# A change to a kernel

A Trainium2 kernel in raw Bass. Each change is traced through the code before it is run; then its result is given, and at the end why.

## The inputs

The reference program's inputs, by name, type and shape:

~~~text
x: float32 [8, 256, 256]
ctx_1024: float32 [8, 77, 256]
L0_attn_mem: float32 [64, 256]
L0_attn_wq: float32 [256, 256]
L0_attn_wk: float32 [256, 256]
L0_attn_wv: float32 [256, 256]
L0_attn_wo: float32 [256, 256]
L0_attn_w1: float32 [1024, 256]
L0_attn_b1: float32 [1024]
L0_attn_w2: float32 [256, 1024]
L0_attn_b2: float32 [256]
L0_attn_lin1: float32 [256, 256]
L0_attn_lin2: float32 [256, 256]
L0_attn_alpha: float32 []
L0_attn_theta: float32 []
L0_xattn_Wq: float32 [256, 256]
L0_xattn_bq: float32 [256]
L0_xattn_Wk: float32 [256, 256]
L0_xattn_bk: float32 [256]
L0_xattn_Wv: float32 [256, 256]
L0_xattn_bv: float32 [256]
L0_xattn_Wo: float32 [256, 256]
L0_xattn_bo: float32 [256]
L0_ffn_router_w: float32 [256, 8]
L0_ffn_router_b: float32 [8]
L0_ffn_routed_w1: float32 [8, 256, 128]
L0_ffn_routed_w3: float32 [8, 256, 128]
L0_ffn_routed_w2: float32 [8, 128, 256]
L0_ffn_shared_w1: float32 [2, 256, 128]
L0_ffn_shared_w3: float32 [2, 256, 128]
L0_ffn_shared_w2: float32 [2, 128, 256]
L1_attn_q_proj: float32 [16, 256, 16]
L1_attn_k_proj: float32 [16, 256, 16]
L1_attn_v_proj: float32 [16, 256, 16]
L1_attn_q_bias: float32 [16, 1, 16]
L1_attn_k_bias: float32 [16, 1, 16]
L1_attn_v_bias: float32 [16, 1, 16]
L1_attn_ln1_g: float32 [256]
L1_attn_ln1_b: float32 [256]
L1_attn_ln2_g: float32 [256]
L1_attn_ln2_b: float32 [256]
L1_attn_ff1_w: float32 [256, 512]
L1_attn_ff1_b: float32 [512]
L1_attn_ff2_w: float32 [512, 256]
L1_attn_ff2_b: float32 [256]
L1_xattn_Wq1: float32 [16, 256, 16]
L1_xattn_bq1: float32 [16, 16]
L1_xattn_Wk1: float32 [16, 256, 16]
L1_xattn_bk1: float32 [16, 16]
L1_xattn_Wv1: float32 [16, 256, 16]
L1_xattn_bv1: float32 [16, 16]
L1_xattn_Wo1: float32 [256, 256]
L1_xattn_bo1: float32 [256]
L1_xattn_Wq2: float32 [16, 256, 16]
L1_xattn_bq2: float32 [16, 16]
L1_xattn_Wk2: float32 [16, 256, 16]
L1_xattn_bk2: float32 [16, 16]
L1_xattn_Wv2: float32 [16, 256, 16]
L1_xattn_bv2: float32 [16, 16]
L1_xattn_Wo2: float32 [256, 256]
L1_xattn_bo2: float32 [256]
L1_ffn_kernel: bfloat16 [256, 256]
L1_ffn_input_scale: float32 [1]
L1_ffn_kernel_scale: float32 [1]
L1_ffn_bias: bfloat16 [256]
L2_attn_w_qkv: float32 [192, 256]
L2_attn_w_out: float32 [256, 64]
L2_xattn_Wq: float32 [256, 256]
L2_xattn_bq: float32 [256]
L2_xattn_Wk: float32 [256, 256]
L2_xattn_bk: float32 [256]
L2_xattn_Wv: float32 [256, 256]
L2_xattn_bv: float32 [256]
L2_xattn_Wo: float32 [256, 256]
L2_xattn_bo: float32 [256]
L2_ffn_gamma_x: float32 [256]
L2_ffn_gamma_slot: float32 [256]
L2_ffn_slot_embeds: float32 [8, 128, 256]
L2_ffn_w1: float32 [256, 1024]
L2_ffn_w2: float32 [1024, 256]
L3_attn_Wa: float32 [256, 256]
L3_attn_ba: float32 [256]
L3_attn_Wb: float32 [256, 256]
L3_attn_bb: float32 [256]
L3_attn_Wc: float32 [256, 256]
L3_attn_bc: float32 [256]
L3_attn_gamma: float32 [256]
L3_attn_beta: float32 [256]
L3_attn_h0: float32 [1, 256]
L3_xattn_fm_w: float32 [16, 16]
L3_xattn_fm_b: float32 [16]
L3_xattn_fc_w: float32 [256, 512]
L3_xattn_fc_b: float32 [256]
L3_ffn_cn_w1: float32 [256, 256]
L3_ffn_cn_b1: float32 [256]
L3_ffn_cn_w2: float32 [256, 128]
L3_ffn_cn_b2: float32 [128]
L3_ffn_cn_w3: float32 [128, 64]
L3_ffn_cn_b3: float32 [64]
L3_ffn_cn_w4: float32 [64, 1]
L3_ffn_cn_b4: float32 [1]
L3_ffn_gc_w1: float32 [256, 128]
L3_ffn_gc_b1: float32 [128]
L3_ffn_gc_w2: float32 [128, 64]
L3_ffn_gc_b2: float32 [64]
L3_ffn_gc_w3: float32 [64, 1]
L3_ffn_gc_b3: float32 [1]
L3_ffn_adaptive_range: float32 [1]
~~~

## The kernel

This version passes the check below. Parts that the changes do not touch are left out, as marked.

~~~python
from contextlib import ExitStack
import concourse.bass as bass
from concourse import mybir
F32 = mybir.dt.float32
BF16 = mybir.dt.bfloat16
U32 = mybir.dt.uint32
I32 = mybir.dt.int32
ALU = mybir.AluOpType
ACT = mybir.ActivationFunctionType
AX = mybir.AxisListType.X
P = 128
B, SEQ, D = 8, 256, 256
TILES = B * SEQ // P
SPARE = 4
KC = D // P
# ... lines 16 to 24 left out
SLOTS, E_SLOT_HID = 1024, 1024
TOPK = 32
NH1 = 64
LN_EPS = 1e-5
# ... lines 29 to 68 left out
def Bag(**things):
    return type("Bag", (), things)
def places(fields):
    at, out = 0, {}
# ... lines 73 to 76 left out
COMMON = ("done", "dve_step", "z", "zT_ps", "zT", "qkv_ps", "q", "kv", "s_ps", "s_sb", "prob", "probT_ps", "probT_a",
          "probT_v", "o_ps", "raw", "back_ps", "o", "oT_ps", "oT", "out_ps", "ctx")
class SignalPool:
    def __init__(self, nc, ctx):
        self.nc, self.ctx, self.sems, self.raised, self.own = nc, ctx, {}, {}, {}
    def called(self, stage, name):
        if name in COMMON:
            return name
        own = self.own.setdefault(stage, {})
        return own.setdefault(name, f"of_stage_{len(own)}")
    def lanes(self, name, n):
        sems = self.sems.setdefault(name, [])
        while len(sems) < n:
# ... lines 90 to 92 left out
class Signals:
    def __init__(self, pool, stage, trips, lanes, ahead=(), **per):
        self.stage, self.trips, self.lanes, self.per = stage, trips, lanes, per
        at = {n: pool.called(stage, n) for n in per}
        self.sems = {n: pool.lanes(at[n], lanes) for n in per}
        self.before = [(sem, value) for n in ("done", "zT") if n in pool.sems
                       for sem, value in zip(pool.sems[n], pool.raised[n]) if value]
        self.base = {n: list(pool.raised[at[n]]) for n in per}
        for n, k in per.items():
            for lane in range(lanes):
                pool.raised[at[n]][lane] += trips * k + (n in ahead)
        self.ends = [pool.raised["done"][lane] for lane in (0, 1)]
    def up(self, name, lane=0):
        return self.sems[name][lane], 1
    def at(self, name, lane, trip, n):
        k = self.per[name]
        assert n <= k, (self.stage, name, n, k)
        return self.sems[name][lane], trip * k + (self.base[name][lane] + n)
class Chain:
    def __init__(self, eng, sig, lane, trip, name="dve_step"):
        self.eng, self.sig, self.lane, self.trip, self.name, self.n = eng, sig, lane, trip, name, 0
    def link(self, ins):
        self.n += 1
        ins.then_inc(*self.sig.up(self.name, self.lane))
        self.eng.wait_ge(*self.sig.at(self.name, self.lane, self.trip, self.n))
    def close(self):
        assert self.n == self.sig.per[self.name], (self.sig.stage, self.n)
# ... lines 120 to 122 left out
class Carve:
    def __init__(self, tensor, size):
        self.tensor, self.size, self.at = tensor, size, 0
    def take(self, *shape, dt=None):
        n = 1
        for s in shape:
            n *= s
        words = n if dt is None else (n + 1) // 2
        ap = self.tensor[:, self.at:self.at + words]
        self.at += words
        assert self.at <= self.size, (self.at, self.size)
        if dt is not None:
            ap = ap.bitcast(dt)
        if len(shape) == 2:
            ap = ap.rearrange("p (a b) -> p a b", a=shape[0])
        if len(shape) == 3:
            ap = ap.rearrange("p (a b c) -> p a b c", a=shape[0], b=shape[1])
        return ap
def enter(k, eng, sig):
    for sem, value in sig.before:
        eng.wait_ge(sem, value)
    sem, value = k.loaded[sig.stage]
    if value:
        eng.wait_ge(sem, value)
def hold(k, eng, name):
    eng.sem_inc(k.held[name], 1)
# ... lines 149 to 154 left out
def w_of(k, stage, name, rows=None):
    at, n = k.pack[stage][name]
# ... lines 157 to 159 left out
    at, n = k.rows[stage][name]
    return k.rowslot[stage][0:1, at:at + n]
def spread_of(k, stage, name):
    at, n = k.spread[stage][name]
    return k.slot[stage][:, at:at + n]
def col_of(k, name, c=0, parts=P):
    at, _ = k.colpos[name]
    return k.cols[0:parts, at + c:at + c + 1]
# ... lines 168 to 171 left out
    at, n = k.maskpos[name]
    return k.masks[:, at:at + n]
RSQRT_STEPS = 10
RSQRT_GUESS = float(0x5F3759DF)
def rsqrt(k, link, y, v, t):
    dve = k.nc.vector
    link(dve.tensor_scalar(y.bitcast(I32), v.bitcast(I32), -0.5, RSQRT_GUESS, ALU.mult, ALU.add))
    for _ in range(3):
        link(dve.scalar_tensor_tensor(t, y, -0.5, y, ALU.mult, ALU.mult))
        link(dve.tensor_tensor(t, t, v, ALU.mult))
        link(dve.scalar_tensor_tensor(y, t, 1.5, y, ALU.add, ALU.mult))
def layernorm(k, ch, src, dst, st):
    v = k.nc.vector
    for t in (0, 1):
        ins = v.bn_stats(st[:, 6 * t:6 * t + 6], src[:, t, :])
    ch.link(ins)
    hold(k, ch.eng, "vector")
    for t in (0, 1):
        ins = v.bn_aggr(st[:, 12 + 2 * t:14 + 2 * t], st[:, 6 * t:6 * t + 6])
    ch.link(ins)
    ch.link(v.tensor_scalar(st[:, 16:18], st[:, 13:16:2], LN_EPS, None, ALU.add))
    rsqrt(k, ch.link, st[:, 18:20], st[:, 16:18], st[:, 20:22])
    for t in (0, 1):
# ... lines 195 to 205 stand in the diff
    hold(k, dve, "vector")
    for t in (0, 1):
        k.nc.vector.bn_stats(k.stats[:, bass.ds((tile + t) * 6, 6)], k.xs[:, bass.ds(tile + t, 1), :].squeeze(1))
def norms_vector(k, dve, s):
    v = k.nc.vector
    ch = Chain(dve, s.sig, 0, 0)
    hold(k, dve, "vector")
    of = lambda t: k.stats[:, 6 * (SPARE + t):6 * (SPARE + t + 1)]
    for t in range(TILES - s.fresh, TILES):
        ins = v.bn_stats(of(t), k.xs[:, SPARE + t, :])
    if s.fresh:
        ch.link(ins)
    else:
        dve.wait_ge(*s.ready)
    hold(k, dve, "vector")
    for t in range(TILES):
        ins = v.bn_aggr(k.norm[:, t, :], of(t))
# ... lines 223 to 228 stand in the diff
    norm, rstd = k.norm[:, tiles, :], k.rstd[:, tiles]
    for t in (0, 1):
        ins = k.nc.vector.tensor_scalar(dst[:, t, :], x[:, t, :], norm[:, t, 0:1], rstd[:, t:t + 1], ALU.subtract,
                                        ALU.mult)
    return ins
def ln_vector(k, dve, sig, lane, trip, buf):
    dve.wait_ge(*sig.at("done", lane, trip, 0))
    hold(k, dve, "vector")
    ln_apply(k, trip, lane, 2, buf.z).then_inc(*sig.up("z", lane))
def transpose_z_tensor(k, pe, sig, lane, trip, src, out):
    for c in range(KC):
        for t in (0, 1):
            ins = k.nc.tensor.transpose(out[:, (2 * c + t) * P:(2 * c + t + 1) * P], src[:, t, c * P:(c + 1) * P],
                                        k.ident[:, :])
    return ins
# ... lines 244 to 246 left out
        ins = k.nc.tensor.matmul(out, lhsT, rhs, start=start and i == 0, stop=i == n - 1)
    if row is not None:
        ins = k.nc.tensor.matmul(out, k.ones[0:1, 0:out.shape[0]], row, start=False, stop=True)
    return ins
def proj_feature(k, out, w, src, cols, n):
    return products(k, out, [(w[:, c, cols:cols + n], src[:, c, :]) for c in range(KC)])
def proj_token(k, out, src, t, w, row=None, kc=KC):
    return products(k, out, [(src[:, c, t:t + P], w[:, c, :]) for c in range(kc)], row)
def zT_tensor(k, pe, sig, trip, bufs, at=1):
    for lane, buf in enumerate(bufs):
        pe.wait_ge(*sig.at("z", lane, trip, 1))
        transpose_z_tensor(k, pe, sig, lane, trip, buf.z, bank(k, lane, at)).then_inc(*sig.up("zT_ps", lane))
def zT_scalar(k, act, sig, trip, bufs, at=1):
    for lane, buf in enumerate(bufs):
        act.wait_ge(*sig.at("zT_ps", lane, trip, 1))
        k.nc.scalar.activation(buf.zT.rearrange("p c t -> p (c t)"), bank(k, lane, at), ACT.Copy)\
            .then_inc(*sig.up("zT", lane))
def lane_buffers(k, lanes=2):
    c = Carve(k.arena, k.arena_size)
    bufs = []
    for _ in range(lanes):
        bufs.append(Bag(z=c.take(2, D), zT=c.take(KC, SEQ), st=c.take(22)))
    return c, bufs
LO, HI = 0, 4
def narrow(p, causal, w="", wide=False):
    return Bag(p=p, causal=causal, rounds=3 if causal else 2, nk=P if causal else CTX, w=w, wide=wide,
               vw=PAD if wide else VW, scale=1.0 / 16.0 if wide else 0.25)
def step(a, n, at):
    return Bag(a=a, n=n, at=at % 2)
# ... lines 276 to 281 left out
def narrow_buffers(c, st, causal, zs=1):
    keys = 2 * (SEQ if causal else CTX)
    return Bag(stage=st, z=[c.take(2, D) for _ in range(zs)], zT=c.take(KC, SEQ), qT=[c.take(KC, SEQ) for _ in (0, 1)],
               kT=[c.take(KC, keys) for _ in (0, 1)], v=[c.take(1 + causal, H, VW) for _ in (0, 1)],
               m=c.take(2, 4, 4), rest=c.take(2, 4, 4), parts=c.take(2, 4, PAD, dt=BF16), mT=c.take(SEQ, dt=BF16),
               prob=c.take(4, 4 * SEQ), prob1=c.take(4, 512 * causal), raw=c.take(4, SEQ), rec=c.take(2, H),
               o=c.take(2, D))
def keys_of(s, u):
    return s.kT[u.at][:, :, 0:2 * (SEQ if u.a.causal else CTX)]
def after(eng, s, u, name, i=1):
    if u is not None:
        eng.wait_ge(*s.sig.at(u.a.p + name, 0, u.n, i))
# ... lines 294 to 335 left out
def pair_tops_vector(k, dve, s, u, r):
    src = k.ps[:, HI:HI + 4, :]
    if not u.a.causal:
        out, src = s.m[:, r], src[:, :, 0:4 * CTX].rearrange("p i (j f) -> p i j f", j=4)
    elif r == 0:
        out, src = s.m[:, 0], src.rearrange("p i (j f) -> p i j f", j=4)
    else:
        out, src = s.m[:, 1, :, 2 * r - 2:2 * r], src.rearrange("p i (j f) -> p i j f", j=2)
    after(dve, s, u, "s_ps", r + 1)
    k.nc.vector.tensor_reduce(out, src, AX, ALU.max).then_inc(*s.sig.up(u.a.p + "top"))
def split_tops_vector(k, dve, s, u):
    v = k.nc.vector
    part = lambda i: s.parts[:, :, :, i:12:3]
# ... lines 349 to 357 left out
def turn_tops_tensor(k, pe, s, u, b, at=0):
# ... lines 359 to 361 left out
        ins = k.nc.tensor.transpose(out[:, t * P:(t + 1) * P], s.parts[:, t].rearrange("p i r -> p (i r)"),
                                    k.identb[:, :])
    ins.then_inc(*s.sig.up(u.a.p + "mT_ps"))
def turn_tops_scalar(k, act, s, u, b, at=0):
    after(act, s, u, "mT_ps")
    k.nc.scalar.activation(s.mT, k.ps[:, b, at:at + P].bitcast(BF16), ACT.Copy).then_inc(*s.sig.up(u.a.p + "mT"))
# ... lines 368 to 387 left out
    every, later, first, second = slice(0, SEQ), slice(P, SEQ), slice(0, P), slice(P, SEQ)
    if not u.a.causal:
        ins = turned_pair(k, s, u, r, every, slice(0, CTX), 0, True)
# ... lines 391 to 398 left out
        ins = turned_pair(k, s, u, r - 1, every, first, 0, False)
# ... lines 400 to 415 left out
        at = j % 2 * SEQ
# ... lines 417 to 451 left out
def flat(tile):
    return tile.rearrange("p c t -> p (c t)")
# ... lines 454 to 478 left out
        ins = proj_feature(k, k.ps[:, b, c * SEQ:(c + 1) * SEQ], w_of(k, s.stage, "wk" + u.a.w, KC), s.zT, c * P, P)
# ... lines 480 to 487 left out
        ins = proj_token(k, k.ps[:, b, t * D:(t + 1) * D], s.zT, t * P, w_of(k, s.stage, "wv" + u.a.w, KC))
# ... lines 489 to 496 left out
        ins = proj_feature(k, k.ps[:, b, c * SEQ:(c + 1) * SEQ], w_of(k, s.stage, "wq" + u.a.w, KC), src, c * P, P)
# ... lines 498 to 501 left out
        ins = k.nc.scalar.activation(s.qT[u.at][:, c, :], k.ps[:, b, c * SEQ:(c + 1) * SEQ], ACT.Identity,
                                     bias=col_of(k, f"{s.stage}_bq{u.a.w}", c))
    ins.then_inc(*s.sig.up(u.a.p + "q"))
def turned_z_tensor(k, pe, s, u, b):
    after(pe, s, u, "z")
    turn_tensor(k, s.z[u.n % len(s.z)], k.ps[:, b, :]).then_inc(*s.sig.up(u.a.p + "zT_ps"))
def turned_z_scalar(k, act, s, u, b):
    after(act, s, u, "zT_ps")
    k.nc.scalar.activation(flat(s.zT), k.ps[:, b, :], ACT.Copy).then_inc(*s.sig.up(u.a.p + "zT"))
# ... lines 511 to 514 left out
        ins = k.nc.vector.tensor_scalar(s.z[u.n % len(s.z)][:, t % 2, :], k.xs[:, SPARE + t, :], k.norm[:, t, 0:1],
                                        k.rstd[:, t:t + 1], ALU.subtract, ALU.mult)
    ins.then_inc(*s.sig.up(u.a.p + "z"))
def token_out_tensor(k, s, src, w, b, kc=KC):
    for t in (0, 1):
        ins = proj_token(k, k.ps[:, b, t * D:(t + 1) * D], src, t * P, w, None, kc)
    return ins
def batch_stats_vector(k, dve, s, n):
# ... lines 523 to 525 left out
        ins = k.nc.vector.bn_stats(k.stats[:, 6 * (SPARE + t):6 * (SPARE + t + 1)], k.xs[:, SPARE + t, :])
    ins.then_inc(*s.sig.up("stats"))
# ... lines 528 to 544 left out
    at = lambda i: steps[i] if 0 <= i < len(steps) else None
# ... lines 546 to 549 left out
    s.oT, s.norms = c.take(KC, SEQ), norms_plan(k, st)
    a = narrow("", False)
    s.steps = [step(a, n, n) for n in range(B)]
    s.sig = Signals(k.signals, st, B, 1, z=1, zT_ps=1, zT=1, oT_ps=1, oT=1, out_ps=1, biased=1, done=1, stats=1,
                    **narrow_signals(a))
    k.stats_ready[st] = s.sig.at("stats", 0, B - 1, 1)
    return s
def L2_xattn_tensor(k, pe, s):
    enter(k, pe, s.sig)
    first = s.steps[0]
# ... lines 560 to 563 left out
    for p in range(B + 1):
        now, last, older, soon, _ = neighbours(s.steps, p)
        if now:
# ... lines 567 to 572 stand in the diff
            pair_scores_tensor(k, pe, s, now, last, 1)
        if soon:
            after(pe, s, older, "done")
# ... lines 576 to 581 stand in the diff
            turned_scores_tensor(k, pe, s, now, 0)
        if last:
            after(pe, s, last, "o")
            after(pe, s, soon, "kv")
            turn_tensor(k, s.o, k.ps[:, 2, :]).then_inc(*s.sig.up("oT_ps"))
        if soon:
# ... lines 588 to 596 stand in the diff
    enter(k, act, s.sig)
    turned_z_scalar(k, act, s, s.steps[0], 3)
    query_scalar(k, act, s, s.steps[0], 3)
    for p in range(B + 1):
# ... lines 601 to 606 stand in the diff
            turn_tops_scalar(k, act, s, now, 3)
            turned_probs_scalar(k, act, s, now, 0)
        if last:
            after(act, s, last, "oT_ps")
            k.nc.scalar.activation(flat(s.oT), k.ps[:, 2, :], ACT.Copy).then_inc(*s.sig.up("oT"))
        if soon:
# ... lines 613 to 618 stand in the diff
    constants_vector(k, s)
    norms_vector(k, dve, s.norms)
# ... lines 621 to 623 left out
    for p in range(B + 1):
        now, last, _, soon, later = neighbours(s.steps, p)
# ... lines 626 to 630 left out
            context_kv_vector(k, dve, s, soon, 2)
        if last:
# ... lines 633 to 638 stand in the diff
    enter(k, pool, s.sig)
    for n in range(B):
# ... lines 641 to 679 left out
    return Bag(st=c.take(2, 6), mv=c.take(2, 2), var=c.take(2), rstd=c.take(2), t=c.take(2), z=c.take(2, D),
               zb=c.take(KC, SEQ, dt=BF16), u=c.take(KC * SEQ), power=c.take(KC * SEQ), near=c.take(KC * SEQ),
               q=c.take(KC, SEQ, dt=BF16), y=c.take(2, D, dt=BF16), kernel=c.take(KC, D, dt=BF16), scale=c.take(1),
               **{n: c.take(2) for n in ("r", "rh", "rl", "sh", "sl", "e", "part", "r1", "r2")})
def fp8_times(s):
    cross = [u for u in s.steps if not u.a.causal]
    last = len(s.steps)
# ... lines 687 to 705 left out
def fp8_turn_scalar(k, act, s, u):
    experts(act, s, u, "zT_ps")
    k.nc.scalar.activation(flat(s.f.zb), k.ps[:, 3, :], ACT.Copy).then_inc(*s.sig.up("f_zT"))
# ... lines 709 to 714 left out
        ins = proj_token(k, k.ps[:, 2, t * D:(t + 1) * D], s.f.q, t * P, s.f.kernel)
# ... lines 716 to 721 left out
def fp8_done_vector(k, dve, s, u):
    v, f, x = k.nc.vector, s.f, x_at(k, u.n)
    experts(dve, s, u, "out_ps")
    v.tensor_scalar(flat(f.y), k.ps[:, 2, :], f.scale, None, ALU.mult).then_inc(*s.sig.up("f_scaled"))
# ... lines 726 to 737 left out
    st = "L1_xattn"
    c = Carve(k.arena, k.arena_size)
    s = narrow_buffers(c, st, True)
    s.oT, s.hT, s.norms = c.take(KC, SEQ), [c.take(KC, SEQ) for _ in (0, 1)], norms_plan(k, st)
# ... lines 742 to 744 left out
    s.steps = [step(kind, n, p) for p, (kind, n) in enumerate(order)]
    s.sig = Signals(k.signals, st, B, 1, oT_ps=1, oT=1, hT_ps=1, hT=1, c_oT_ps=1, c_oT=1, out_ps=1, biased=1, c_done=1,
                    done=1, stats=1, **narrow_signals(a), **narrow_signals(b), **fp8_signals())
    s.ready = Signals(k.signals, st, 1, 1, f_prep=27, f_kernel=1)
    k.stats_ready["L1_ffn"] = s.sig.at("stats", 0, B - 1, 1)
    return s
def L1_xattn_tensor(k, pe, s):
    enter(k, pe, s.sig)
    first = s.steps[0]
# ... lines 754 to 758 left out
    for p in range(len(s.steps) + 2):
        now, last, older, soon, _ = neighbours(s.steps, p)
# ... lines 761 to 770 left out
        if older and older.a.causal:
            pe.wait_ge(*s.sig.at("hT", 0, older.n, 1))
# ... lines 773 to 794 left out
        elif soon:
# ... lines 796 to 799 left out
            pe.wait_ge(*s.sig.at("hT", 0, soon.n, 1))
# ... lines 801 to 823 left out
def L1_xattn_scalar(k, act, s):
# ... lines 825 to 828 left out
    for p in range(len(s.steps) + 2):
# ... lines 830 to 847 left out
        if last and last.a.causal:
# ... lines 849 to 852 left out
            ins.then_inc(*s.sig.up("hT"))
# ... lines 854 to 857 left out
def L1_xattn_vector(k, dve, s):
# ... lines 859 to 867 left out
    prep = Chain(dve, s.ready, 0, 0, "f_prep")
# ... lines 869 to 959 left out
def left_scalar(k, act, s, u, t):
    after(act, s, u, "s_ps", t + 1)
    k.nc.scalar.activation(s.left[t], k.ps[:, HI:HI + 4, 0:4 * CTX], ACT.Copy).then_inc(*s.sig.up("x_left"))
# ... lines 963 to 1004 left out
def context_kv_scalar(k, act, s, u, b, first):
    after(act, s, u, "kv_ps")
    if first:
        src = cut(k.ps[:, b, 0:2 * P], chunk=KC)
        for c in range(KC):
            for ab in (0, 1):
                ins = k.nc.scalar.activation(s.kT[u.at][:, c, ab * CTX:(ab + 1) * CTX], src[:, c, 0:CTX], ACT.Identity,
                                             scale=col_of(k, "halves", ab), bias=s.kb[:, c, ab:ab + 1])
# ... lines 1013 to 1069 left out
def L0_selected_tensor(k, pe, s):
# ... lines 1071 to 1081 left out
    pe.wait_ge(*k.loaded["L0_ffn"])
# ... lines 1083 to 1141 left out
def expert_gated_scalar(k, act, s, u, j):
# ... lines 1143 to 1147 left out
    else:
        for e in (0, 1):
            ins = k.nc.scalar.activation(f.h3[i][:, e * EH:(e + 1) * EH], h[:, e * EH:(e + 1) * EH], ACT.Copy,
                                         scale=f.gate[:, t, 2 * g + e:2 * g + e + 1])
# ... lines 1152 to 1631 left out
def group_prob_scalar(k, act, s, n, g):
# ... lines 1633 to 1637 left out
    k.nc.scalar.activation(s.prob[at % PROBS], k.ps[:, base:base + 3, :].rearrange("p b f -> p (b f)"), ACT.Exp,
                           scale=NH1 ** -0.5).then_inc(*s.sig.up("prob"))
# ... lines 1640 to 1918 left out
SC = SLOTS // P
SH_HALF = SLOTS // 2
# ... lines 1921 to 2084 left out
def window_oT_scalar(k, act, s, u):
# ... lines 2086 to 2088 left out
    dst = s.oT.rearrange("p c (t q) -> p c t q", t=2)[:, :, 0:tiles, 0:u.rows]
# ... lines 2090 to 2207 left out
def grad_eT_scalar(k, act, s, g):
    late(act, g, "eT_ps")
    k.nc.scalar.activation(s.eT[g.i][:, :, 0:g.rows], cut(k.ps[:, 5 + 2 * g.i, 0:KC * P], c=KC)[:, :, 0:g.rows],
                           ACT.Copy).then_inc(*g.sig.up("eT"))
# ... lines 2212 to 2306 left out
def L0_attn_tensor(k, pe, s):
# ... lines 2308 to 2366 left out
    pe.wait_ge(*s.gg.at("summed", 0, TILES - 1, 1))
# ... lines 2368 to 2370 left out
    k.nc.tensor.matmul(k.ps[:, 1, 0:D], s.ones, s.e_sum, start=True, stop=True).then_inc(*s.update.up("db_ps"))
# ... lines 2372 to 2389 left out
def L0_attn_scalar(k, act, s):
# ... lines 2391 to 2426 left out
    for n in range(B + 1):
        last = n - 1 if n else None
        for i in range(4):
# ... lines 2430 to 2433 left out
            if i == 1:
                act.wait_ge(*s.memory.at("swaT_ps", 0, last, 1))
                k.nc.scalar.activation(flat(s.swaT), k.ps[:, 0, :], ACT.Copy).then_inc(*s.memory.up("swaT"))
            if i == 2:
# ... lines 2438 to 2442 left out
                k.nc.scalar.activation(flat(s.omT), k.ps[:, 0, :], ACT.Copy).then_inc(*s.memory.up("omT"))
# ... lines 2444 to 2465 left out
def L0_attn_vector(k, dve, s, x_loaded, const_loaded, n_const):
# ... lines 2467 to 2488 left out
    dve.wait_ge(*k.loaded["L0_attn"])
# ... lines 2490 to 2551 left out
def L0_attn_gpsimd(k, pool, s):
    pool.wait_ge(*s.setup.at("ready", 0, 0, 1))
    grad_sums_gpsimd(k, pool, s, tile_of(s, None))
    for t in range(TILES):
# ... lines 2556 to 2559 left out
        k.nc.gpsimd.tensor_tensor(s.g1, s.g1, s.swa_all[:, 2 * n:2 * n + 2, :], ALU.mult).then_inc(*s.memory.up("gated"))
        pool.wait_ge(*s.memory.at("gated", 0, n, 1))
        k.nc.gpsimd.tensor_tensor(x, x, s.g1, ALU.add).then_inc(*s.memory.up("merged"))
# ... lines 2563 to 2583 stand in the diff
                  g_z=1, g_zT_ps=1, g_zT=1, g_ab_ps=1, g_a=1, g_b=1, g_c_ps=1, g_c=1, g_o=1, g_out_ps=1,
                  g_step=34, done=1, stats=1)
# ... lines 2586 to 2599 stand in the diff
        n = 8 * half + j
        if n >= 2:
            pe.wait_ge(*s.sig.at("hid", 0, e, n - 1))
        elif n == 0:
            pe.wait_ge(*s.sig.at("slots", 0, e, 1))
# ... lines 2605 to 2609 left out
        proj_feature(k, k.ps[:, 4 + j % 2, :], w1, s.buf.slotsT[:, :, half * 512:(half + 1) * 512], j * P, P)\
# ... lines 2611 to 2624 left out
def combined_tensor(k, pe, s, e):
    for name, n in (("proc", 2), ("combT_a", 1), ("combT_v", 1)):
        pe.wait_ge(*s.sig.at(name, 0, e, n))
    for t in (0, 1):
        ins = products(k, k.ps[:, 6, t * D:(t + 1) * D],
                       [(s.buf.combT[:, n, t * P:(t + 1) * P], s.buf.out[:, n, :]) for n in range(SC)])
    ins.then_inc(*s.sig.up("out_ps"))
def slot_zT_tensor(k, pe, s, f):
    pe.wait_ge(*s.sig.at("z", 0, f, 1))
# ... lines 2634 to 2645 stand in the diff
                                    k.ident[:, :])
    return ins
def logits_turn_tensor(k, pe, s, f):
    pe.wait_ge(*s.sig.at("l", 0, f, 1))
    for t in (0, 1):
        ins = to_token_tensor(k, s.buf.l.rearrange("p (n t) -> p n t", n=SC), t)
    ins.then_inc(*s.sig.up("l_ps"))
def dispatch_turn_tensor(k, pe, s, f):
    pe.wait_ge(*s.sig.at("disp", 0, f, 1))
# ... lines 2655 to 2658 left out
def slots_tensor(k, pe, s, f):
# ... lines 2660 to 2666 left out
    ins.then_inc(*s.sig.up("slots_ps"))
def combine_turn_tensor(k, pe, s, f):
    pe.wait_ge(*s.sig.at("slots", 0, f, 1))
# ... lines 2670 to 2675 left out
def scan_z_tensor(k, pe, s, n):
    pe.wait_ge(*s.sig.at("g_z", 0, n, 1))
    turn_tensor(k, s.g.zn, k.ps[:, 7, :]).then_inc(*s.sig.up("g_zT_ps"))
# ... lines 2679 to 2691 left out
def scan_out_tensor(k, pe, s, n):
# ... lines 2693 to 2695 left out
    for t in (0, 1):
        for c in range(KC):
            ins = k.nc.tensor.transpose(k.ps[:, 4, (2 * t + c) * P:(2 * t + c + 1) * P],
# ... lines 2699 to 2725 stand in the diff
        if e is not None:
            processed_tensor(k, pe, s, e, 0, 0, 2)
# ... lines 2728 to 2750 left out
def gelu_scalar(k, act, s, e, half, first, last):
    for j in range(first, last):
# ... lines 2753 to 2755 left out
        k.nc.scalar.activation(s.buf.hT[:, j, :], k.ps[:, 4 + j % 2, :], ACT.Gelu).then_inc(*s.sig.up("hid"))
# ... lines 2757 to 2774 left out
    scan_in_scalar(k, s.g.c, 4, ACT.Identity, "L3_attn_bc").then_inc(*s.sig.up("g_c"))
def L2_ffn_scalar(k, act, s):
# ... lines 2777 to 2795 stand in the diff
            scan_z_scalar(k, act, s, n)
            scan_ab_scalar(k, act, s, n)
        if f is not None:
            act.wait_ge(*sig.at("l", 0, f, 1))
            for i in range(SC):
                ins = a(buf.ex[:, i, :], buf.l[:, i * SEQ:(i + 1) * SEQ], ACT.Exp,
                        bias=buf.m[:, i:i + 1], accum_out=buf.m[:, SC + i:SC + i + 1])
            ins.then_inc(*sig.up("ex"))
# ... lines 2804 to 2814 left out
        if f is not None:
            act.wait_ge(*sig.at("dispT_ps", 0, f, 1))
            a(buf.disp[:, 0, :], flat(k.ps[:, 0:2, :]), ACT.Copy).then_inc(*sig.up("dispT_a"))
        if e is not None:
            gelu_scalar(k, act, s, e, 1, 4, 8)
        if f is not None:
            act.wait_ge(*sig.at("slots_ps", 0, f, 1))
            for c in range(KC):
                ins = a(buf.slotsT[:, c, :], flat(k.ps[:, 2 * c:2 * c + 2, :]), ACT.Copy,
                        scale=col_of(k, "L2_ffn_gx", c))
            ins.then_inc(*sig.up("slots"))
# ... lines 2826 to 2828 left out
            a(flat(buf.combT[:, 0:SC // 2, :]), flat(k.ps[:, 0:2, :]), ACT.Copy).then_inc(*sig.up("combT_a"))
# ... lines 2830 to 2878 left out
def scan_done_vector(k, dve, s, n, ch):
# ... lines 2880 to 2883 left out
    ch.close()
    batch_stats_vector(k, dve, s, n)
# ... lines 2886 to 2905 stand in the diff
        if n is not None:
            scan = Chain(dve, sig, 0, n, "g_step")
# ... lines 2908 to 2916 stand in the diff
                .then_inc(*sig.up("disp"))
            dve.wait_ge(*sig.at("l_ps", 0, f, 1))
            v.tensor_reduce(buf.m[:, 2 * SC:2 * SC + 2], k.ps[:, 0:4, :].rearrange("p (t h) f -> p t (h f)", t=2), AX,
                            ALU.max, negate=True).then_inc(*sig.up("cmax"))
# ... lines 2921 to 2924 left out
        if f is not None:
            dve.wait_ge(*sig.at("dispT_ps", 0, f, 1))
            v.tensor_copy(buf.disp[:, 1, :], flat(k.ps[:, 2:4, :])).then_inc(*sig.up("dispT_v"))
# ... lines 2928 to 2941 left out
        if f is not None:
# ... lines 2943 to 2945 left out
            v.tensor_copy(flat(buf.combT[:, SC // 2:SC, :]), flat(k.ps[:, 2:4, :])).then_inc(*sig.up("combT_v"))
# ... lines 2947 to 2988 left out
def features_q_scalar(k, act, s, u, b):
    after(act, s, u, "q_ps")
    k.nc.scalar.activation(s.qT[u.at].rearrange("p (c f) q -> p f c q", f=2),
                           k.ps[:, b:b + 2, :].rearrange("p f (c q) -> p f c q", c=2), ACT.Exp,
                           scale=col_of(k, "sign"), bias=s.bias).then_inc(*s.sig.up("q"))
# ... lines 2994 to 2997 left out
def features_v_scalar(k, act, s, u):
# ... lines 2999 to 3001 left out
    k.nc.scalar.activation(v[:, :, HD:FW], vz, ACT.Exp, scale=-1.0).then_inc(*s.sig.up("kv"))
# ... lines 3003 to 3075 left out
def L3_xattn_scalar(k, act, s):
# ... lines 3077 to 3082 left out
    for p in range(B + 1):
        now, last, _, soon, _ = neighbours(s.steps, p)
        if last:
            pair_raw_scalar(k, act, s, last, 1)
            act.wait_ge(*s.sig.at("sum_ps", 0, last.n, 1))
            k.nc.scalar.activation(s.sums, k.ps[:, 2, 0:SEQ], ACT.Copy).then_inc(*s.sig.up("sum"))
# ... lines 3089 to 3107 left out
def L3_xattn_vector(k, dve, s):
# ... lines 3109 to 3112 left out
    v.tensor_tensor(s.bias, col_of(k, "L3_xattn_bf"), col_of(k, "sign"), ALU.mult).then_inc(*s.ready.up("zeros"))
# ... lines 3114 to 3161 left out
def duo_zT_tensor(k, pe, s, p):
# ... lines 3163 to 3170 left out
    ins.then_inc(*s.start.up("zT_ps"))
# ... lines 3172 to 3253 left out
def second_gelu_scalar(k, act, s, u):
    act.wait_ge(*s.unit.at("h2_ps", 0, u, 1))
    k.nc.scalar.activation(s.h2, k.ps[:, 2, :], ACT.Gelu, bias=col_of(k, "L3_ffn_cb2")).then_inc(*s.unit.up("h2"))
# ... lines 3257 to 3260 left out
def local_coupling_scalar(k, act, s, u):
# ... lines 3262 to 3264 left out
    k.nc.scalar.activation(s.th, k.ps[:, 4, :], ACT.Tanh, bias=s.half_b[:, 0:1], scale=0.5).then_inc(*s.unit.up("tf"))
def duo_zT_scalar(k, act, s, p):
    act.wait_ge(*s.start.at("zT_ps", 0, p, 1))
    k.nc.scalar.activation(s.oT[p][:, 0, :], k.ps[:, turn_banks(p)[0], :], ACT.Copy).then_inc(*s.start.up("zT"))
# ... lines 3269 to 3308 left out
def duo_zT_vector(k, dve, s, p):
    dve.wait_ge(*s.start.at("zT_ps", 0, p, 1))
# ... lines 3311 to 3380 left out
def build(nc, a):
    ctx = ExitStack()
    with ctx:
        sb = lambda name, shape, dt=F32: ctx.enter_context(nc.sbuf_tensor(name, shape, dt))
# ... lines 3385 to 3400 left out
        slots = [sb(f"weights_{i}", [P, slot_size[i]]) for i in (0, 1)]
# ... lines 3402 to 3424 left out
        sem = lambda name: ctx.enter_context(nc.semaphore(name))
        k.held = {e: sem("held_" + e) for e in ("vector", "gpsimd", "tensor")}
        x_loaded, const_loaded, k.mem_loaded = sem("x_loaded"), sem("const_loaded"), sem("mem_loaded")
        slot_loaded = [sem(f"weights_{i}_loaded") for i in (0, 1)]
        total = [0, 0]
        loads = {}
        for i, st in enumerate(STAGES):
            n, m, d = sizes[st]
            loads[st] = (n > 0) + (m > 0) + len(SPREAD.get(st, []))
            total[i % 2] += 16 * loads[st]
            k.loaded[st] = (slot_loaded[i % 2], total[i % 2])
# ... lines 3436 to 3440 left out
        s["L2_attn"] = width_one_plan(k)
        s["L2_xattn"] = turned_plan(k, "L2_xattn")
# ... lines 3443 to 3448 stand in the diff
        ends["L2_ffn"] = [s["L2_ffn"].sig.at("slotted", 0, B - 1, 1)]
        ends["L3_attn"] = [s["L2_ffn"].sig.at("done", 0, B - 1, 1)]
# ... lines 3451 to 3453 left out
        constants = [(k.ctxT, "ctxT"), (k.ident, "ident"), (k.identb, "identb"), (k.pick, "pick"), (k.masks, "masks"), (k.cols, "cols"),
                     (k.ones, "ones"), (k.fp8_kernel_t, "fp8_kernel")]
# ... lines 3456 to 3459 left out
        def _(sp):
            def load(st):
                i = STAGES.index(st)
                if i >= 2:
                    for sem, value in ends[STAGES[i - 2]]:
                        sp.wait_ge(sem, value)
                n, m, _ = sizes[st]
                sem, _ = k.loaded[st]
                if n:
                    sp.dma_start(k.slot[st][:, 0:n], a["w_" + st][:, :]).then_inc(sem, 16)
                if m:
                    sp.dma_start(k.rowslot[st][0:1, row_start[st]:row_start[st] + m], a["r_" + st][:, :])\
                        .then_inc(sem, 16)
                for name in SPREAD.get(st, []):
                    sp.dma_start(spread_of(k, st, name), a[st + "_" + name].unsqueeze(0).broadcast_to([P, D]))\
                        .then_inc(sem, 16)
            sp.dma_start(k.xs[:, SPARE:SPARE + TILES, :], a["x"].rearrange("t p d -> p t d")).then_inc(x_loaded, 16)
# ... lines 3477 to 3483 left out
            for tile, name in constants:
                dst = tile[:, :, :] if name == "ctxT" else tile[:, :]
                src = a[name].rearrange("(c p) t -> p c t", p=P) if name == "ctxT" else a[name][:, :]
                sp.dma_start(dst, src).then_inc(const_loaded, 16)
# ... lines 3488 to 3541 left out
def layouts(i):
# ... lines 3543 to 3655 left out
    ahead = {"self": [seen] * 4, "keyA": [seen.T, all_] * 2, "keyC": [seen.T] * 4,
# ... lines 3657 to 3672 left out
~~~

## The check

Each version is built for the chip and then run in the instruction-level simulator with its race detector on. The run must end, and the outputs must be finite and agree with the reference within bounds. A version can fail by a data race, a semaphore race, a deadlock, NaN or inf, wrong values, a read of memory that it has not written, or a refusal by the build. The simulator fills memory that was never written with NaN and refuses most reads of bytes that still belong to an earlier tile.

## Change 1, to the kernel above

~~~diff
--- before.py
+++ after.py
@@ -195,11 +195,12 @@
         ins = v.tensor_scalar(dst[:, t, :], src[:, t, :], st[:, 12 + 2 * t:13 + 2 * t], st[:, 18 + t:19 + t],
                               ALU.subtract, ALU.mult)
     return ins
-def norms_plan(k, stage):
+def norms_plan(k, stage, split=0):
     earlier = STAGES[STAGES.index(stage) - 1]
     fresh = 0 if earlier in k.stats_ready else {"L0_attn": TILES, "L3_attn": 2}.get(stage, 4)
-    return Bag(sig=Signals(k.signals, stage, 1, 1, dve_step=2 + (fresh > 0) + RSQRT_STEPS),
-               fresh=fresh, ready=k.stats_ready.get(earlier))
+    return Bag(sig=Signals(k.signals, stage, 1, 1, dve_step=2 + (fresh > 0) + RSQRT_STEPS,
+                           **({"n_step": 2 + RSQRT_STEPS} if split else {})),
+               fresh=fresh, ready=k.stats_ready.get(earlier), split=split)
 def stats_vector(k, dve, sig, lane, trip, lanes=2):
     tile = trip * (2 * lanes) + (2 * lane + SPARE - 2 * lanes)
     dve.wait_ge(*sig.at("done", lane, trip, 0))
@@ -223,6 +224,20 @@
     ch.link(ins)
     ch.link(v.tensor_scalar(k.var, k.norm[:, 0:TILES, 1:2].rearrange("p t o -> p (t o)"), LN_EPS, None, ALU.add))
     rsqrt(k, ch.link, k.rstd[:, 0:TILES], k.var, k.newton)
+    ch.close()
+def norms_part_vector(k, dve, s, part):
+    v = k.nc.vector
+    first, last = (0, s.split) if part == 0 else (s.split, TILES)
+    ch = Chain(dve, s.sig, 0, 0, "n_step" if part else "dve_step")
+    sem, value = s.ready
+    dve.wait_ge(sem, value - (TILES - last) // 2)
+    hold(k, dve, "vector")
+    for t in range(first, last):
+        ins = v.bn_aggr(k.norm[:, t, :], k.stats[:, 6 * (SPARE + t):6 * (SPARE + t + 1)])
+    ch.link(ins)
+    var = k.var[:, first:last]
+    ch.link(v.tensor_scalar(var, k.norm[:, first:last, 1:2].rearrange("p t o -> p (t o)"), LN_EPS, None, ALU.add))
+    rsqrt(k, ch.link, k.rstd[:, first:last], var, k.newton[:, first:last])
     ch.close()
 def ln_apply(k, trip, lane, lanes, dst):
     x, tiles = x_of(k, trip, lane, lanes), bass.ts(trip * lanes + lane, 2)
@@ -567,6 +582,10 @@
             pair_scores_tensor(k, pe, s, now, last, 0)
         if last:
             pair_outputs_tensor(k, pe, s, last, older, 1)
+        if not now:
+            slot_zT_tensor(k, pe, s.ahead, 0)
+        if 5 <= p <= 7:
+            pe.wait_ge(*s.ahead.prep.at("seT", 0, 0, p - 4))
         if soon:
             turned_z_tensor(k, pe, s, soon, 3)
         if now:
@@ -576,6 +595,8 @@
             context_kv_tensor(k, pe, s, soon, 2)
         if last:
             pair_back_tensor(k, pe, s, last)
+        if not now:
+            logits_tensor(k, pe, s.ahead, 0, 0, 4)
         if now:
             after(pe, s, soon, "zT")
             turn_tops_tensor(k, pe, s, now, 3)
@@ -588,9 +609,16 @@
             query_tensor(k, s, soon, s.zT, 3)
         if now:
             turned_scores_tensor(k, pe, s, now, 1)
+        if not now:
+            logits_tensor(k, pe, s.ahead, 0, 4, 6)
         if last:
             after(pe, s, last, "oT")
             token_out_tensor(k, s, s.oT, w_of(k, s.stage, "wo", KC), 2).then_inc(*s.sig.up("out_ps"))
+        if not now:
+            logits_tensor(k, pe, s.ahead, 0, 6, 8)
+        if 4 <= p <= 7:
+            after(pe, s, soon, "q")
+            embeds_tensor(k, pe, s.ahead, p - 4)
         if now:
             pair_outputs_tensor(k, pe, s, now, last, 0)
 def L2_xattn_scalar(k, act, s):
@@ -601,6 +629,8 @@
         now, last, _, soon, _ = neighbours(s.steps, p)
         if last:
             pair_raw_scalar(k, act, s, last, 1)
+        if not now:
+            slot_zT_scalar(k, act, s.ahead, 0)
         if soon:
             turned_z_scalar(k, act, s, soon, 3)
         if now:
@@ -613,6 +643,8 @@
             query_scalar(k, act, s, soon, 3)
         if now:
             turned_probs_scalar(k, act, s, now, 1)
+            if 4 <= p <= 7:
+                embeds_scalar(k, act, s.ahead, p - 4)
             pair_raw_scalar(k, act, s, now, 0)
 def L2_xattn_vector(k, dve, s):
     enter(k, dve, s.sig)
@@ -633,6 +665,12 @@
             mean_vector(k, dve, s, last)
         if later:
             turned_z_vector(k, dve, s, later, soon)
+        if 3 <= p <= 4:
+            embeds_vector(k, dve, s.ahead, p - 3)
+        if p == 2:
+            norms_part_vector(k, dve, s.ahead.norms, 0)
+        if 5 <= p <= 6:
+            first_slot_z_vector(k, dve, s.ahead, p - 5)
         if last:
             batch_done_vector(k, dve, s, last.n, 2)
 def L2_xattn_gpsimd(k, pool, s):
@@ -2563,21 +2601,20 @@
 def in_steps(n):
     return n if 0 <= n < B else None
 def slots_plan(k):
-    c, bufs = lane_buffers(k, 1)
-    buf = bufs[0]
+    c = Carve(k.arena, k.arena_size)
+    buf = Bag(hT=c.take(E_SLOT_HID // P, SH_HALF), slotsT=c.take(KC, SLOTS), out=c.take(SC, D), disp=c.take(2, SLOTS))
+    buf.z, buf.zT = c.take(2, D), c.take(KC, SEQ)
     buf.seT, buf.norm, buf.slots = c.take(KC, SLOTS), c.take(3 * SC), w_of(k, "L2_ffn", "slots", SC)
     buf.ex = c.take(SC, SEQ)
-    buf.disp = c.take(2, SLOTS)
     buf.l = c.take(2 * SLOTS)
     buf.combT = c.take(SC, SEQ)
-    buf.slotsT, buf.hT, buf.out = c.take(KC, SLOTS), c.take(E_SLOT_HID // P, SH_HALF), c.take(SC, D)
     buf.m, buf.rec = c.take(2 * SC + 4), c.take(2)
     buf.zn, buf.sq = c.take(2, D), c.take(2, D)
     g = Bag(st=c.take(2, 6), mv=c.take(2, 2), var=c.take(2), rstd=c.take(2), t=c.take(2), z=c.take(2, D), zn=c.take(2, D),
             zT=c.take(KC, SEQ), a=c.take(KC, SEQ), b=c.take(KC, SEQ), c=c.take(KC, SEQ), prod=c.take(KC, SEQ),
             sum=c.take(KC, SEQ), ones=c.take(SEQ))
-    norms = norms_plan(k, "L2_ffn")
-    prep = Signals(k.signals, "L2_ffn", 1, 1, se=1, seT_ps=1, seT=1, dve_step=k.steps["slots_prep"])
+    norms = norms_plan(k, "L2_ffn", 2)
+    prep = Signals(k.signals, "L2_ffn", 1, 1, se=1, seT_ps=4, seT=4, dve_step=k.steps["slots_prep"])
     sig = Signals(k.signals, "L2_ffn", B, 1, z=1, zT_ps=1, zT=1, lT_ps=1, ex=1, l=1, l_ps=1, cmax=1, comb=1,
                   disp=1, dispT_ps=1, dispT_a=1, dispT_v=1, slots_ps=1, slots=1, combT_ps=1, combT_a=1, combT_v=1,
                   hid_ps=16, hid=16, proc_ps=2, proc=2, out_ps=1, slotted=1, dve_step=k.steps["L2_ffn"],
@@ -2586,14 +2623,60 @@
     k.stats_ready["L3_attn"] = sig.at("stats", 0, B - 1, 1)
     return Bag(norms=norms, buf=buf, g=g, prep=prep, sig=sig)
 def rms_vector(k, ch, src, dst, squares, st, n):
+    rms_sums_vector(k, ch, src, squares, st, n)
+    return rms_scale_vector(k, ch, src, dst, st, n)
+def rms_sums_vector(k, ch, src, squares, st, n):
     v = k.nc.vector
     ch.link(v.tensor_tensor(squares, src, src, ALU.mult))
     ch.link(v.tensor_reduce(st[:, 0:n], squares, AX, ALU.add))
+def rms_scale_vector(k, ch, src, dst, st, n):
+    v = k.nc.vector
     rsqrt(k, ch.link, st[:, n:2 * n], st[:, 0:n], st[:, 2 * n:3 * n])
     ch.link(v.tensor_scalar(st[:, n:2 * n], st[:, n:2 * n], 1e12, None, ALU.min))
     for i in range(n):
         ins = v.tensor_scalar(dst[:, i, :], src[:, i, :], st[:, n + i:n + i + 1], float(D) ** 0.5, ALU.mult, ALU.mult)
     return ins
+def logits_bank(f):
+    return 4 if f == 0 else 0
+def embeds_vector(k, dve, s, part):
+    buf, v = s.buf, k.nc.vector
+    if part == 0:
+        s.embeds = Chain(dve, s.prep, 0, 0)
+        dve.wait_ge(*k.loaded["L2_ffn"])
+        v.memset(buf.m, 0.0)
+        v.memset(s.g.ones, 1.0)
+        rms_sums_vector(k, s.embeds, buf.slots, buf.ex.rearrange("p n t -> p (n t)").rearrange("p (n d) -> p n d", n=SC),
+                        buf.norm, SC)
+    else:
+        rms_scale_vector(k, s.embeds, buf.slots, buf.slots, buf.norm, SC).then_inc(*s.prep.up("se"))
+        s.embeds.close()
+def embeds_tensor(k, pe, s, i):
+    pe.wait_ge(*s.prep.at("se", 0, 0, 1))
+    c, half = i // 2, i % 2
+    for n in range(4):
+        ins = k.nc.tensor.transpose(k.ps[:, 3, n * P:(n + 1) * P], s.buf.slots[:, 4 * half + n, c * P:(c + 1) * P],
+                                    k.ident[:, :])
+    ins.then_inc(*s.prep.up("seT_ps"))
+def embeds_scalar(k, act, s, i):
+    c, half = i // 2, i % 2
+    act.wait_ge(*s.prep.at("seT_ps", 0, 0, i + 1))
+    k.nc.scalar.activation(s.buf.seT[:, c, half * 512:(half + 1) * 512], k.ps[:, 3, :], ACT.Copy,
+                           scale=col_of(k, "L2_ffn_gs", c)).then_inc(*s.prep.up("seT"))
+def first_slot_z_vector(k, dve, s, part):
+    buf = s.buf
+    if part == 0:
+        s.first = Chain(dve, s.sig, 0, 0)
+        hold(k, dve, "vector")
+        s.first.link(ln_apply(k, 0, 0, 1, buf.z))
+        rms_sums_vector(k, s.first, buf.z, buf.sq, buf.norm, 2)
+    else:
+        rms_scale_vector(k, s.first, buf.z, buf.zn, buf.norm, 2).then_inc(*s.sig.up("z"))
+def slot_zT_scalar(k, act, s, f):
+    act.wait_ge(*s.sig.at("zT_ps", 0, f, 1))
+    for c in range(KC):
+        ins = k.nc.scalar.activation(s.buf.zT[:, c, :], k.ps[:, logits_bank(f), c * SEQ:(c + 1) * SEQ], ACT.Copy,
+                                     scale=col_of(k, "L2_ffn_gx", c))
+    ins.then_inc(*s.sig.up("zT"))
 def hidden_tensor(k, pe, s, e, half, first, last):
     w1 = w_of(k, "L2_ffn", "w1", KC)
     for j in range(first, last):
@@ -2634,12 +2717,18 @@
     if f:
         pe.wait_ge(*s.sig.at("combT_a", 0, f - 1, 1))
         pe.wait_ge(*s.sig.at("combT_v", 0, f - 1, 1))
-    transpose_z_tensor(k, pe, s.sig, 0, f, s.buf.zn, k.ps[:, 0, :]).then_inc(*s.sig.up("zT_ps"))
-def logits_tensor(k, pe, s, f):
-    pe.wait_ge(*s.sig.at("zT", 0, f, 1))
-    for n in range(SC):
-        ins = proj_feature(k, k.ps[:, n // 2, n % 2 * SEQ:(n % 2 + 1) * SEQ], s.buf.seT, s.buf.zT, n * P, P)
-    ins.then_inc(*s.sig.up("lT_ps"))
+    transpose_z_tensor(k, pe, s.sig, 0, f, s.buf.zn, k.ps[:, logits_bank(f), :])\
+        .then_inc(*s.sig.up("zT_ps"))
+def logits_tensor(k, pe, s, f, first=0, last=8):
+    if first == 0:
+        pe.wait_ge(*s.sig.at("zT", 0, f, 1))
+        if f == 0:
+            pe.wait_ge(*s.prep.at("seT", 0, 0, 4))
+    for n in range(first, last):
+        ins = proj_feature(k, k.ps[:, logits_bank(f) + n // 2, n % 2 * SEQ:(n % 2 + 1) * SEQ], s.buf.seT, s.buf.zT, n * P,
+                           P)
+    if last == SC:
+        ins.then_inc(*s.sig.up("lT_ps"))
 def to_token_tensor(k, src, t):
     for n in range(SC):
         ins = k.nc.tensor.transpose(k.ps[:, 2 * t + n // 4, n % 4 * P:(n % 4 + 1) * P], src[:, n, t * P:(t + 1) * P],
@@ -2699,27 +2788,19 @@
                                         s.g.b[:, c, t * P:(t + 1) * P], k.ident[:, :])
     ins.then_inc(*s.sig.up("g_out_ps"))
 def L2_ffn_tensor(k, pe, s):
-    buf, tr = s.buf, k.nc.tensor.transpose
     enter(k, pe, s.prep)
-    pe.wait_ge(*s.prep.at("se", 0, 0, 1))
-    for n in range(SC):
-        for c in range(KC):
-            ins = tr(k.ps[:, 2 * c + n // 4, n % 4 * P:(n % 4 + 1) * P], buf.slots[:, n, c * P:(c + 1) * P],
-                     k.ident[:, :])
-    ins.then_inc(*s.prep.up("seT_ps"))
-    pe.wait_ge(*s.prep.at("seT", 0, 0, 1))
     pe.wait_ge(*k.loaded["L3_attn"])
     for step in range(B + 2):
         e, f, n = in_steps(step - 1), in_steps(step), in_steps(step - 2)
         if e is not None:
             hidden_tensor(k, pe, s, e, 0, 0, 4)
-        if f is not None:
+        if f:
             slot_zT_tensor(k, pe, s, f)
         if e is not None:
             hidden_tensor(k, pe, s, e, 0, 4, 8)
         if n is not None:
             scan_z_tensor(k, pe, s, n)
-        if f is not None:
+        if f:
             logits_tensor(k, pe, s, f)
         if n is not None:
             scan_ab_tensor(k, pe, s, n)
@@ -2777,19 +2858,12 @@
     sig, buf, a = s.sig, s.buf, k.nc.scalar.activation
     flat = lambda ap: ap.rearrange("p b f -> p (b f)")
     enter(k, act, s.prep)
-    act.wait_ge(*s.prep.at("seT_ps", 0, 0, 1))
-    for c in range(KC):
-        ins = a(buf.seT[:, c, :], flat(k.ps[:, 2 * c:2 * c + 2, :]), ACT.Copy, scale=col_of(k, "L2_ffn_gs", c))
-    ins.then_inc(*s.prep.up("seT"))
     for step in range(B + 2):
         e, f, n = in_steps(step - 1), in_steps(step), in_steps(step - 2)
         if e is not None:
             gelu_scalar(k, act, s, e, 0, 0, 4)
-        if f is not None:
-            act.wait_ge(*sig.at("zT_ps", 0, f, 1))
-            for c in range(KC):
-                ins = a(buf.zT[:, c, :], k.ps[:, 0, c * SEQ:(c + 1) * SEQ], ACT.Copy, scale=col_of(k, "L2_ffn_gx", c))
-            ins.then_inc(*sig.up("zT"))
+        if f:
+            slot_zT_scalar(k, act, s, f)
         if e is not None:
             gelu_scalar(k, act, s, e, 0, 4, 8)
         if n is not None:
@@ -2886,20 +2960,14 @@
 def L2_ffn_vector(k, dve, s):
     sig, buf, v = s.sig, s.buf, k.nc.vector
     flat = lambda ap: ap.rearrange("p b f -> p (b f)")
-    prep = Chain(dve, s.prep, 0, 0)
     enter(k, dve, s.prep)
-    norms_vector(k, dve, s.norms)
-    v.memset(buf.m, 0.0)
-    v.memset(s.g.ones, 1.0)
-    rms_vector(k, prep, buf.slots, buf.slots, buf.out, buf.norm, SC).then_inc(*s.prep.up("se"))
-    dve.wait_ge(*s.prep.at("seT", 0, 0, 1))
-    prep.close()
     for step in range(B + 2):
         e, f, n = in_steps(step - 1), in_steps(step), in_steps(step - 2)
-        if f is not None:
+        if f == 0:
+            ch = s.first
+        elif f is not None:
             ch = Chain(dve, sig, 0, f)
-            if f:
-                dve.wait_ge(*sig.at("slots_ps", 0, f - 1, 1))
+            dve.wait_ge(*sig.at("slots_ps", 0, f - 1, 1))
             hold(k, dve, "vector")
             ch.link(ln_apply(k, f, 0, 1, buf.z))
             rms_vector(k, ch, buf.z, buf.zn, buf.sq, buf.norm, 2).then_inc(*sig.up("z"))
@@ -2908,9 +2976,11 @@
             scan_z_vector(k, dve, s, n, scan)
         if f is not None:
             dve.wait_ge(*sig.at("lT_ps", 0, f, 1))
-            v.tensor_reduce(buf.m[:, 0:SC], k.ps[:, 0:4, :].rearrange("p b (c t) -> p (b c) t", c=2), AX, ALU.max,
-                            negate=True)
-            v.tensor_copy(buf.l, flat(k.ps[:, 0:4, :])).then_inc(*sig.up("l"))
+            logits = k.ps[:, logits_bank(f):logits_bank(f) + 4, :]
+            v.tensor_reduce(buf.m[:, 0:SC], logits.rearrange("p b (c t) -> p (b c) t", c=2), AX, ALU.max, negate=True)
+            v.tensor_copy(buf.l, flat(logits)).then_inc(*sig.up("l"))
+            if f == 0:
+                norms_part_vector(k, dve, s.norms, 1)
             dve.wait_ge(*sig.at("ex", 0, f, 1))
             ch.link(v.reciprocal(buf.m[:, SC:2 * SC], buf.m[:, SC:2 * SC]))
             v.tensor_tensor(buf.ex, buf.ex, buf.m[:, SC:2 * SC].unsqueeze(2).broadcast_to([P, SC, SEQ]), ALU.mult)\
@@ -3443,6 +3513,7 @@
         s["L2_ffn"] = slots_plan(k)
         s["L3_xattn"] = features_plan(k)
         s["L3_ffn"] = coupling_plan(k)
+        s["L2_xattn"].ahead = s["L2_ffn"]
         ends = {st: [(sem, value) for sem, value in zip(s[st].sig.sems["done"], s[st].sig.ends) if value]
                 for st in s if st != "L0_xattn"}
         ends["L0_ffn"] = [s["L0_xattn"].sig.at("done", 0, B - 1, 1)]
~~~

### Trace

1. Hunks in order.
 - `norms_plan` gets `split`. With a split its Signals also carry `n_step=12`.
 - `norms_part_vector` is new. It touches k.stats, k.norm, k.var, k.newton, k.rstd, the semaphore in `s.ready`, k.held["vector"], and `dve_step` or `n_step`.
 - `L2_xattn_tensor`: at p=8, `slot_zT_tensor` and `logits_tensor` for f=0 (banks 4..7). At p=5..7, a wait on `seT`. At p=4..7, `embeds_tensor` into bank 3.
 - `L2_xattn_scalar`: `embeds_scalar` at p=4..7, `slot_zT_scalar` at p=8.
 - `L2_xattn_vector`: norms part 0 at p=2, embeds parts at p=3,4, first z at p=5,6.
 - `slots_plan`: the carve order changes, `buf.st` goes, and `seT_ps=4, seT=4`.
 - `rms_vector` is split in two. `logits_bank`, `embeds_*`, `first_slot_z_vector` and `slot_zT_scalar` are added.
 - `L2_ffn_tensor/scalar/vector`: the preparation block goes, and f=0 is skipped for z, zT and logits.
 - `build`: `s["L2_xattn"].ahead = s["L2_ffn"]`.

2. Arena. Does anything of L2_ffn written during L2_xattn lie on live L2_xattn bytes? The new order starts with hT 8*512=4096, slotsT 2048, out 2048 and disp 2048 words, so z starts at word 10240. L2_xattn takes zT 512, qT 1024, prob 4*1024=4096, raw 1024, o 512 and oT 512, plus z, kT, v and small tiles. `zs`, CTX and VW stand on left-out lines. The total cannot be formed, but the four tiles put first are the ones not written until the ffn loop. No fault is shown here.

3. Chain counts. Part 0 of the norms links bn_aggr, the epsilon add and rsqrt (1+3*3=10), giving 12. `dve_step=2+0+10=12`, so it closes. Part 1 links the same 12 under `n_step`. The embeds chain links 2, then 10+1, giving 13, the same links as the old `rms_vector` call that closed on `slots_prep`. The f=0 chain keeps 1+2+11 links before z, as before.

4. Order of `dve_step`. In `slots_plan` the bases run norms, then prep, then sig. The vector engine issues norms part 0 at p=2, prep at p=3,4 and sig from p=5, which matches. `dve_step` is in COMMON and is therefore shared with L2_xattn. The printed `Signals` call of L2_xattn has no `dve_step`, apart from what `narrow_signals` adds on lines left out. Its norms use it only before the loop.

5. Norms part 0 waits `value - (TILES - last) // 2` = value-(16-2)//2 = value-7. `stats_ready` for L2_xattn is `at("stats", 0, 7, 1)` = S+8, where S is the base. The wait is S+1, met by the stats of batch 0. `batch_done_vector` for batch 0 runs at p=1, and part 0 at p=2. This closes.

6. Common names z, zT_ps and zT. Can L2_ffn raise `z` before L2_xattn has raised its eight? The vector engine raises xattn z for `later`=p+2, the last (7) at p=5. The ffn z is raised at the end of part 1 at p=6. The ffn zT_ps and zT come at p=8, after all xattn ones (`soon` ends at p=6). The bases therefore agree with the running counts.

7. Own names. Are `se`, `seT_ps` and `seT` private to L2_ffn? `called` returns, for a name outside COMMON, `own.setdefault(name, f"of_stage_{len(own)}")`, where `own` is per stage but the string holds no stage. The n-th own name of every stage is the same semaphore, since `pool.lanes(at[n], lanes)` looks it up by that string.

8. Positions for L2_xattn. Its norms Signals carry only `dve_step` (COMMON). In `s.sig`, the names z, zT_ps, zT, oT_ps, oT and out_ps are COMMON, `biased` is of_stage_0, done is COMMON, and `stats` is of_stage_1. The narrow signals follow from of_stage_2 on wherever they are not COMMON.

9. Positions for L2_ffn. `norms_plan(k, "L2_ffn", 2)` runs first and makes `n_step` of_stage_0. Prep then makes `se` of_stage_1, `seT_ps` of_stage_2 and `seT` of_stage_3. So `se` shares its semaphore with the `stats` of L2_xattn.

10. Value waited for. `self.base` is read from `pool.raised` at construction. `build` constructs L2_xattn before L2_ffn, and the former adds `trips * k` = 8 to raised for of_stage_1. Thus base(se)=S+8, and `s.prep.at("se", 0, 0, 1)` is S+9.

11. Could the wait of S+9 be met at p=4? PE reaches `embeds_tensor(k, pe, s.ahead, 0)` at p=4 and waits there. The count holds stats of batches 0,1,2 (raised at p=1,2,3), +1 from `se` at p=4, and +1 from batch 3 at the end of p=4. That is S+5. The missing four are stats of batches 4..7.

12. Where do those come from? The stats of batch 4 follow `batch_done_vector` at p=5, which belongs to the output projection `out_ps` of step 4. PE issues that at p=5, behind the blocked wait. PE also still owes `pair_outputs_tensor(k, pe, s, now, last, 0)` for step 4 and everything later. PE waits on vector stats that wait on PE. No other engine raises the semaphore far enough: ScalarE at p=4 reaches `embeds_scalar` and waits for `seT_ps`, which only the blocked PE raises.

13. Could an alias save it, with some other L2_ffn signal on of_stage_1? Only `se` of that stage has that position, and the ffn loop runs after xattn on every engine. Nothing supplies the four increments.

14. Before the change the same sharing was sound, because `se` was waited for in `L2_ffn_tensor`, when all eight stats were due without any further PE work behind the wait. The move into the xattn loop is what puts the wait ahead of its own supply. The `seT_ps` and `seT` waits at p=4..7 have the same form: their bases include eight trips of whatever L2_xattn signals sit at positions 2 and 3.

15. Remaining places. Bank 3 in `embeds_tensor`: `after(pe, s, soon, "q")` covers the query read of bank 3 for the first use, and the `seT` waits at p=5 and p=6 precede `turned_z_tensor` into bank 3, the one at p=7 `turn_tops_tensor`. The logits of f=0 in banks 4..7 follow the last score work in HI. The first bank, 4, is rewritten by logits only after `zT`. Weights: `dve.wait_ge(*k.loaded["L2_ffn"])` precedes the in-place scaling. That load waits only for L2_attn, so it does not add to the cycle.

16. Weighing. A semaphore race on of_stage_2 or of_stage_3 is possible in principle, but the PE stops before its first `seT_ps` increment. The increments of of_stage_1 by the `stats` of L2_xattn and by `se` all come from the vector queue. The hang at p=4 holds on every schedule: PE needs S+9 where at most S+5 can arrive. The forecast is a deadlock.

Verdict before the run: it deadlocks (chance of passing: 5 in 100).

### Result

The version deadlocked.

~~~text
DeadlockException: Deadlock detected!
simulate(): machine quiescent with 32 timeline(s) still parked — deadlock:
  core 0 I-12818: parked on SemWait { wait: SyncWait { sync_type: semaphore, id: 112, ant_name: Some("of_stage_1_0"), wait_mode: sem_ge_imm, wait_value: Some(42), wait_reg: None }, receive_overhead_ns: 29 }
  core 0 I-1300: parked on SemWait { wait: SyncWait { sync_type: semaphore, id: 133, ant_name: Some("z_0"), wait_mode: sem_ge_imm, wait_value: Some(40), wait_reg: None }, receive_overhead_ns: 35 }
  core 0 I-19298: parked on SemWait { wait: SyncWait { sync_type: semaphore, id: 113, ant_name: Some("of_stage_2_0"), wait_mode: sem_ge_imm, wait_value: Some(47), wait_reg: None }, receive_overhead_ns: 8 }
[cut]
~~~

## Why change 1 failed

Another version passed the same check. Against the failing version:

~~~diff
--- before.py
+++ after.py
@@ -82,6 +82,8 @@
     def called(self, stage, name):
         if name in COMMON:
             return name
+        if name.startswith("early_"):
+            return f"{name}_of_{stage}"
         own = self.own.setdefault(stage, {})
         return own.setdefault(name, f"of_stage_{len(own)}")
     def lanes(self, name, n):
@@ -585,7 +587,7 @@
         if not now:
             slot_zT_tensor(k, pe, s.ahead, 0)
         if 5 <= p <= 7:
-            pe.wait_ge(*s.ahead.prep.at("seT", 0, 0, p - 4))
+            pe.wait_ge(*s.ahead.prep.at("early_seT", 0, 0, p - 4))
         if soon:
             turned_z_tensor(k, pe, s, soon, 3)
         if now:
@@ -2614,7 +2616,7 @@
             zT=c.take(KC, SEQ), a=c.take(KC, SEQ), b=c.take(KC, SEQ), c=c.take(KC, SEQ), prod=c.take(KC, SEQ),
             sum=c.take(KC, SEQ), ones=c.take(SEQ))
     norms = norms_plan(k, "L2_ffn", 2)
-    prep = Signals(k.signals, "L2_ffn", 1, 1, se=1, seT_ps=4, seT=4, dve_step=k.steps["slots_prep"])
+    prep = Signals(k.signals, "L2_ffn", 1, 1, early_se=1, early_seT_ps=4, early_seT=4, dve_step=k.steps["slots_prep"])
     sig = Signals(k.signals, "L2_ffn", B, 1, z=1, zT_ps=1, zT=1, lT_ps=1, ex=1, l=1, l_ps=1, cmax=1, comb=1,
                   disp=1, dispT_ps=1, dispT_a=1, dispT_v=1, slots_ps=1, slots=1, combT_ps=1, combT_a=1, combT_v=1,
                   hid_ps=16, hid=16, proc_ps=2, proc=2, out_ps=1, slotted=1, dve_step=k.steps["L2_ffn"],
@@ -2648,20 +2650,20 @@
         rms_sums_vector(k, s.embeds, buf.slots, buf.ex.rearrange("p n t -> p (n t)").rearrange("p (n d) -> p n d", n=SC),
                         buf.norm, SC)
     else:
-        rms_scale_vector(k, s.embeds, buf.slots, buf.slots, buf.norm, SC).then_inc(*s.prep.up("se"))
+        rms_scale_vector(k, s.embeds, buf.slots, buf.slots, buf.norm, SC).then_inc(*s.prep.up("early_se"))
         s.embeds.close()
 def embeds_tensor(k, pe, s, i):
-    pe.wait_ge(*s.prep.at("se", 0, 0, 1))
+    pe.wait_ge(*s.prep.at("early_se", 0, 0, 1))
     c, half = i // 2, i % 2
     for n in range(4):
         ins = k.nc.tensor.transpose(k.ps[:, 3, n * P:(n + 1) * P], s.buf.slots[:, 4 * half + n, c * P:(c + 1) * P],
                                     k.ident[:, :])
-    ins.then_inc(*s.prep.up("seT_ps"))
+    ins.then_inc(*s.prep.up("early_seT_ps"))
 def embeds_scalar(k, act, s, i):
     c, half = i // 2, i % 2
-    act.wait_ge(*s.prep.at("seT_ps", 0, 0, i + 1))
+    act.wait_ge(*s.prep.at("early_seT_ps", 0, 0, i + 1))
     k.nc.scalar.activation(s.buf.seT[:, c, half * 512:(half + 1) * 512], k.ps[:, 3, :], ACT.Copy,
-                           scale=col_of(k, "L2_ffn_gs", c)).then_inc(*s.prep.up("seT"))
+                           scale=col_of(k, "L2_ffn_gs", c)).then_inc(*s.prep.up("early_seT"))
 def first_slot_z_vector(k, dve, s, part):
     buf = s.buf
     if part == 0:
@@ -2723,7 +2725,7 @@
     if first == 0:
         pe.wait_ge(*s.sig.at("zT", 0, f, 1))
         if f == 0:
-            pe.wait_ge(*s.prep.at("seT", 0, 0, 4))
+            pe.wait_ge(*s.prep.at("early_seT", 0, 0, 4))
     for n in range(first, last):
         ins = proj_feature(k, k.ps[:, logits_bank(f) + n // 2, n % 2 * SEQ:(n % 2 + 1) * SEQ], s.buf.seT, s.buf.zT, n * P,
                            P)
~~~

The deadlock is an alias of semaphores. `called` returns `own.setdefault(name, f"of_stage_{len(own)}")`, so a private name's semaphore depends only on its position in its stage. In L2_xattn `biased` takes `of_stage_0` and `stats` takes `of_stage_1`. In L2_ffn `n_step` now comes first, so `se` takes `of_stage_1` and `seT_ps` takes `of_stage_2`.

The base of `se` therefore includes all eight `stats` trips. `embeds_tensor` waits for it at p=4, inside the L2_xattn loop. With S the count before L2_xattn, the wait is for S+9; the message shows 42, so S is 33. The stats of batches 0 to 3 and `se` give at most 38. The missing four need `out_ps` from steps that TensorE issues after this wait. The message's `of_stage_2_0` wait for 47 is likely `embeds_scalar`; the engines are not named, and the owner of the `z_0` wait cannot be told from the printed lines.

The repair's `return f"{name}_of_{stage}"` and the `early_` names give the three signals their own semaphores, whose bases include no L2_xattn trips. That cures it. The deciding rule is the code's own counting. A chip would hang too (not run): the Trainium skill's page on debugging hangs lists unsatisfiable semaphore waits as a cause.

The trace in hindsight. The forecast was right. Steps 7 to 12 decided it: the position naming, `se` on the semaphore of `stats`, S+9 against at most S+5. The message's `of_stage_1_0` at 42 fits that position, though it does not name the waiting engine.

Step 14 is false in "Before the change the same sharing was sound" and "when all eight stats were due". Without `split` there was no `n_step`, so `se` was `of_stage_0`, shared with `biased`; the late wait in `L2_ffn_tensor` protected it there.

Step 16's possible semaphore race on `of_stage_2` or `of_stage_3` is gone from the passing version for these signals. Step 2 rested on left-out sizes, and step 15's weight load on the left-out `STAGES`; the passing version supports both.

To carry over. When a wait moves into an earlier stage's loop and semaphores are shared by position, work out which earlier signal holds the same position, and whether the increments in the wait's base are all issued without work queued behind that wait.
